# A change to a kernel

A Trainium2 kernel in raw Bass. Each change is traced through the code before it is run; then its result is given, and at the end why.

## The inputs

From the reference program:

~~~python
kernel_name = 'mk_pixart_resid_d2_seqx_r4_528a12'
~~~

The reference program's inputs, by name, type and shape:

~~~text
x: float32 [4, 512, 256]
ctx_1024: float32 [4, 64, 256]
condB_tau: float32 [4]
fside_BxS2_0: float32 [4, 64]
L0_xcond_Wq: float32 [256, 256]
L0_xcond_bq: float32 [256]
L0_xcond_Wk: float32 [256, 256]
L0_xcond_bk: float32 [256]
L0_xcond_Wv: float32 [256, 256]
L0_xcond_bv: float32 [256]
L0_xcond_Wo: float32 [256, 256]
L0_xcond_bo: float32 [256]
L0_ffn_W_r: float32 [256, 256]
L0_ffn_W_k: float32 [256, 256]
L0_ffn_W_v: float32 [256, 256]
L0_ffn_mu_r: float32 [256]
L0_ffn_mu_k: float32 [256]
L1_xcond_Wq: float32 [256, 256]
L1_xcond_bq: float32 [256]
L1_xcond_Wk: float32 [256, 256]
L1_xcond_bk: float32 [256]
L1_xcond_Wv: float32 [256, 256]
L1_xcond_bv: float32 [256]
L1_xcond_Wo: float32 [256, 256]
L1_xcond_bo: float32 [256]
L1_ffn_W1: float32 [8, 256, 1024]
L1_ffn_b1: float32 [8, 1024]
L1_ffn_W2: float32 [8, 1024, 256]
L1_ffn_b2: float32 [8, 256]
L1_ffn_Wr: float32 [256, 8]
L1_ffn_br: float32 [8]
~~~

## The kernel

This version passes the check below. Parts that the changes do not touch are left out, as marked.

~~~python
from contextlib import ExitStack
import concourse.bass as bass
from concourse import mybir
F32, BF16 = mybir.dt.float32, mybir.dt.bfloat16
I32, U32 = mybir.dt.int32, mybir.dt.uint32
ALU = mybir.AluOpType
ACT = mybir.ActivationFunctionType
AX_X = mybir.AxisListType.X
P = 128
B, L, S, D = 4, 512, 64, 256
H, E = 16, 16
C = D // P
JT = L // P
NT = B * JT
G = H // C
PAIRS = H // 2
VW = 2 * (E + 1)
X, FF = 8, 1024
KF = FF // P
EPS = 1e-5
REGION = B * L
SLOTS = (2 * B * L - X) // P + X
# ... lines 23 to 26 left out
PAIR = 2
TILES = PAIR * JT
HALVES = JT // 2
ATT = PAIR * JT
WK, WV, WQ, WO = (0, 1), (2, 3), (4, 5), (6, 7)
FR, FK, FV = 8, 9, 10
MATS = 11
FIRST_MATS = 5
# ... lines 35 to 56 stand in the diff
                out.append(("norm", 2 * l + 1, (n - 2 - first) // JT, (n - 2 - first) % JT))
            if n > first:
                out.append(("turn_out", n - 1))
            if n < last:
                out.extend([("scores", n + 1), ("shift", n + 1), ("exp", n + 1)])
            else:
                out.extend(between.get(-1, []))
            out.append(("values", n))
            if n > first:
                out.append(("project", n - 1))
            out.extend(between.get(n - first, []))
# ... lines 68 to 85 stand in the diff
    out.extend([("choose", 1, part) for part in range(3)] + [("ranks", 1), ("choose", 1, 3), ("places", 1)])
    out.extend(("scatter", 1, j) for j in range(JT))
# ... lines 88 to 94 stand in the diff
    def value(self, i, k):
        return i * self.per + k
def build(nc, x_in, ctx_in, tau_in, mats_in, cols_in, vecs_in, w1_in, w2_in, wr_in, out):
    routed = nc.dram_tensor("routed_rows", (ROWS, RW), F32, kind="Internal").ap()
    stack = ExitStack()
    with stack:
# ... lines 101 to 104 left out
        def sem(name):
            return stack.enter_context(nc.semaphore(name))
        def signal(name, per):
            return Signal(sem(name), per)
        EW = C * FF + KF * D
        EARLY = 4
        experts = sb("experts", [P, X * EW])
# ... lines 112 to 125 left out
        keys = lent(2 * C, B * S)
# ... lines 127 to 132 left out
        def mat(m, c):
            return mats[:, m * C + c, :]
        x = sb("x", [P, NT, D])
        rows3 = sb("rows3", [3, VECS], BF16)
        xn = sb("xn", [P, TILES, RW])
        probs = sb("probs", [P, H * S])
# ... lines 139 to 145 stand in the diff
        ones3 = ones[0:3, :]
        quarter = sb("quarter", [3, P], BF16)
        mask = sb("mask", [P, G])
        cols = sb("cols", [P, COLS])
# ... lines 150 to 153 left out
        fstat = sb("fstat", [P, TILES, 6])
        mv = sb("mv", [P, TILES, 2])
        veps = sb("veps", [P, TILES])
        rstd = sb("rstd", [P, TILES])
        fstat0 = sb("fstat0", [P, NT, 6])
# ... lines 159 to 169 left out
        token = sb("token", [P, NT])
        count = sb("count", [P, X])
        where_ = sb("where", [P, 2, TILES], U32)
        vecs = sb("vecs", [P, VECW])
# ... lines 174 to 183 stand in the diff
        slot_w = sb("slot_w", [P, SLOTS, 3])
        slot_tok = sb("slot_tok", [P, 1], U32)
        iota_s = sb("iota_s", [P, SLOTS])
        ge = probs[:, 0:SLOTS * X].rearrange("p (s e) -> p s e", e=X)
# ... lines 188 to 192 left out
        slot_exp = sb("slot_exp", [1, SLOTS], I32)
        ps_t = [pb("ps_t0", 512), pb("ps_t1", 512)]
        ps_s = pb("ps_s", 1024)
        ps_p = pb("ps_p", 1024)
        ps_o = pb("ps_o", 512)
        ps_w = pb("ps_w", 512)
        ld_ctx, ld_mats, ld_more, ld_small, ld_vecs = (sem(n) for n in ("ld_ctx", "ld_mats", "ld_more", "ld_small", "ld_vecs"))
        ld_wr = sem("ld_wr")
        ld_x = [sem(f"ld_x{i}") for i in range(B // PAIR)]
        ld_rows3, ld_fill, ld_early, ld_late, ld_last = (sem(n) for n in ("ld_rows3", "ld_fill", "ld_early", "ld_late", "ld_last"))
        mv0_ready, rstd0_ready = sem("mv0_ready"), sem("rstd0_ready")
        const_ready = sem("const_ready")
        const_step = sem("const_step")
        split_ready = sem("split_ready")
# ... lines 207 to 213 stand in the diff
        rstd_ready = signal("rstd_ready", 24)
        xn_ready = signal("xn_ready", 32)
        turned = signal("turned", len(TURN))
        turn_read = signal("turn_read", len(TURN))
# ... lines 218 to 222 left out
        exp_done = signal("exp_done", 2 * ATT * C)
        pt_done = signal("pt_done", 2 * ATT * C)
        pt_out = signal("pt_out", 2 * ATT * C)
# ... lines 226 to 232 stand in the diff
        key_done = signal("key_done", PAIR * C)
        relu_done = signal("relu_done", PAIR * C)
        kact_done = signal("kact_done", PAIR * C)
# ... lines 236 to 241 stand in the diff
        gexp_done = signal("gexp_done", PAIR)
        chosen_done = signal("chosen_done", PAIR)
        packed_done = signal("packed_done", PAIR)
        rows_free = [sem(f"rows_free{g}") for g in range(PAIR)]
        scattered = [signal(f"scattered{g}", 16 * 2 * JT) for g in range(PAIR)]
        passed = sem("passed")
        xout = sem("xout")
        tab_step = sem("tab_step")
        tables = sem("tables")
        xg_loaded = sem("xg_loaded")
# ... lines 252 to 262 stand in the diff
        added = sem("added")
        PRE_KEYS = 2 * C * B
        PRE_VALS = 2 * B * 2
        def mixed(w, g, c):
            return (qT, kbd)[w][:, g, c, :]
        def kact(g, c):
            return xnT[:, g, c, 1:L + 1]
        def gate_of(g, half):
            return qT[:, g, half, :]
# ... lines 272 to 275 left out
        def load_expert(eng, e, done):
            at = e * EW
            eng.dma_start(experts[:, at:at + C * FF].rearrange("p (c f) -> p c f", c=C),
                          w1_in[e].rearrange("(c p) f -> p c f", p=P)).then_inc(done, 16)
            eng.dma_start(experts[:, at + C * FF:at + EW].rearrange("p (k d) -> p k d", k=KF),
                          w2_in[e].rearrange("(k p) d -> p k d", p=P)).then_inc(done, 16)
        block = stack.enter_context(nc.Block())
        @block.sync
        def _(sp):
            sp.dma_start(ctxT, ctx_in.rearrange("(c p) (b s) -> p c b s", p=P, b=B)).then_inc(ld_ctx, 16)
            src = mats_in.rearrange("m (c p) n -> p (m c) n", p=P)
            x_tiles = x_in.rearrange("(t p) d -> p t d", p=P)
            sp.dma_start(x[:, 0:TILES, :], x_tiles[:, 0:TILES, :]).then_inc(ld_x[0], 16)
            sp.dma_start(mats[:, 0:FIRST_MATS * C, :], src[:, 0:FIRST_MATS * C, :]).then_inc(ld_mats, 16)
            sp.dma_start(mats[:, FIRST_MATS * C:, :], src[:, FIRST_MATS * C:, :]).then_inc(ld_more, 16)
            sp.dma_start(x[:, TILES:NT, :], x_tiles[:, TILES:NT, :]).then_inc(ld_x[1], 16)
            sp.wait_ge(split_ready, 3)
            for i in range(3):
                sp.dma_start(rows3[i:i + 1, :].rearrange("o (p k) -> o p k", k=VECW), vpart[:, i, :]).then_inc(ld_rows3, 16)
# ... lines 295 to 299 left out
            def write_out(i):
                sp.wait_ge(x_done.sem, x_done.value(i, x_done.per))
                sp.dma_start(out[0:B * L, :].rearrange("(t p) d -> p t d", p=P)[:, bass.ds(i * TILES, TILES), :],
                             x[:, bass.ds(i * TILES, TILES), :]).then_inc(xout, 16)
            with sp.Fori(0, B // PAIR - 1) as i:
                write_out(i)
                for g in range(PAIR):
                    sp.wait_ge(scattered[g].sem, scattered[g].value(i, scattered[g].per))
                    sp.sem_inc(rows_free[g], 1)
# ... lines 309 to 311 left out
            sp.wait_ge(tables, 2)
            for done_ in scattered:
                sp.wait_ge(done_.sem, B // PAIR * done_.per)
            def load_slot(s):
                row = sp.value_load(slot_row[0:1, bass.ds(s, 1)], min_val=0, max_val=ROWS - P)
                sp.dma_start(xg, routed[bass.ds(row, P), :]).then_inc(xg_loaded, 16)
# ... lines 318 to 327 left out
        def _(pool):
            fill = empty[:, :]
            pool.memset(fill, 0.0).then_inc(const_step, 1)
# ... lines 331 to 333 left out
            pool.memset(ident[:, :], 0.0).then_inc(const_step, 1)
# ... lines 335 to 358 left out
            for i in range(B // PAIR):
                at = slice(i * TILES, (i + 1) * TILES)
# ... lines 361 to 365 left out
            with pool.Fori(0, B // PAIR) as i:
                def norm(k, g, j):
# ... lines 368 to 396 left out
            with pool.Fori(0, SLOTS) as s:
                pool.wait_ge(tok_out, s + 1)
                pool.sem_inc(passed, 1)
                pool.indirect_dma_start(out=out, out_offset=bass.IndirectOffsetOnAxis(ap=slot_tok[:, 0:1], axis=0),
                                        in_=ysb[:, :], in_offset=None, compute_op=ALU.add).then_inc(added, 16)
                pool.wait_ge(added, 16 * s + 16)
                pool.sem_inc(ysb_free, 1)
        @block.scalar
        def _(act):
            act.dma_start(vecs[:, :], vecs_in.rearrange("(p k) -> p k", k=VECW)).then_inc(ld_vecs, 16)
            act.dma_start(cols[:, :], cols_in).then_inc(ld_small, 16)
# ... lines 408 to 410 left out
            act.dma_start(out[B * L:B * L + P, :], empty[:, 0:D]).then_inc(xout, 16)
            act.wait_ge(ld_small, 32)
            act.wait_ge(pre_step, 2 + 2 + TILES + 1)
            with act.Fori(0, B // PAIR) as i:
                def copy_turned(n, to, width):
                    act.wait_ge(turned.sem, turned.value(i, n + 1))
                    act.activation(to, ps_t[n % 2][:, 0:width], ACT.Copy).then_inc(turn_read.sem, 1)
                def turn(k, g, h):
# ... lines 419 to 421 left out
                def queries(l, g):
                    for c in range(C):
                        n = (PAIR * l + g) * C + c + 1
                        act.wait_ge(q_done.sem, q_done.value(i, n))
                        act.activation(qT[:, g, c, :], (ps_w, ps_o)[c][:, :], ACT.Identity,
                                       bias=cols[:, BQ[l] + c:BQ[l] + c + 1]).then_inc(q_out.sem, 1)
                def exp(n):
# ... lines 429 to 434 left out
                def turn_probs(n):
                    for c in range(C):
# ... lines 437 to 439 left out
                        act.activation(probsT[:, c * PAIRS // C:(c + 1) * PAIRS // C, :].rearrange("p a t -> p (a t)"),
                                       ps_p[:, c * 512:(c + 1) * 512], ACT.Copy).then_inc(pt_out.sem, 1)
                def before(g):
                    act.wait_ge(turn_read.sem, turn_read.value(i, TURN["turn", 1, g, HALVES - 1] + 1))
# ... lines 444 to 447 left out
                def key(g):
                    for c in range(C):
                        act.wait_ge(key_done.sem, key_done.value(i, g * C + c + 1))
                        if c == 0:
                            act.wait_ge(mixk_done.sem, mixk_done.value(i, (g + 1) * C))
                            act.wait_ge(mixr_done.sem, mixr_done.value(i, (g + 1) * C))
                        act.activation(kact(g, c), ps_s[:, c * L:(c + 1) * L], ACT.Relu).then_inc(relu_done.sem, 1)
                def gate(g):
                    for half in range(2):
                        act.wait_ge(rg_done.sem, rg_done.value(i, g * 2 + half + 1))
                        act.activation(gate_of(g, half), ps_p[:, half * 512:(half + 1) * 512], ACT.Tanh,
                                       scale=0.5).then_inc(gate_done.sem, 1)
                def logits(g):
                    copy_turned(TURN["logits", g], r8[:, g, 10].rearrange("p t e -> p (t e)"), JT * X)
                def choose(g, part):
# ... lines 463 to 470 left out
                stage_of({"turn": turn, "turn_out": turn_out, "queries": queries, "exp": exp, "turn_probs": turn_probs,
                          "before": before, "key": key, "gate": gate, "logits": logits, "choose": choose,
                          "ranks": ranked})
# ... lines 474 to 496 stand in the diff
            pe.wait_ge(ld_mats, 16)
            n = 0
            for l in range(2):
                for c in range(C):
                    bank = (ps_w, ps_o)[n % 2]
                    if n >= 2:
                        pe.wait_ge(pre_ev, B * (n - 1))
                    for k in range(C):
                        mm = pe.matmul(bank[:, 0:B * S], mat(WK[l], k)[:, c * P:(c + 1) * P], ctxT[:, k, :, 0:S],
                                       start=(k == 0), stop=(k == C - 1))
                    mm.then_inc(pre_mm, 1)
# ... lines 508 to 511 left out
            for l in range(2):
                for b in range(B):
                    bank = (ps_w, ps_o)[m % 2]
                    pe.wait_ge(pre_ev, PRE_KEYS - B + B * m if m < 2 else PRE_KEYS + 2 * (m - 1))
                    for k in range(C):
                        pe.matmul(bank[:, 0:D], ctxT[:, k, b, :], mat(WV[l], k), start=(k == 0), stop=False)
                    pe.matmul(bank[:, 0:D], ones3, rows3[:, BV[l]:BV[l] + D], start=False, stop=True).then_inc(pre_mm, 1)
# ... lines 519 to 522 left out
            with pe.Fori(0, B // PAIR) as i:
                frees = {}
                def wait_free(bank):
                    if bank in frees:
                        signal_, n = frees[bank]
                        pe.wait_ge(signal_.sem, signal_.value(i, n))
# ... lines 529 to 532 left out
                def transposed(n, tiles):
                    bank = turn_bank(n)
                    for c in range(C):
                        for m, tile in enumerate(tiles):
                            at = (c * len(tiles) + m) * P
                            mm = pe.transpose(bank[:, at:at + P], tile[:, c * P:(c + 1) * P], ident[:, :])
                    mm.then_inc(turned.sem, 1)
                def turn(k, g, h):
                    pe.wait_ge(xn_ready.sem, xn_ready.value(i, k * TILES + g * JT + 2 * h + 2))
                    transposed(TURN["turn", k, g, h], [xn[:, g * JT + 2 * h + m, 0:D] for m in range(2)])
                def queries(l, g):
                    pe.wait_ge(turn_read.sem, turn_read.value(i, TURN["turn", 2 * l, g, HALVES - 1] + 1))
                    for c in range(C):
                        n = (PAIR * l + g) * C + c + 1
                        wait_free("wo"[c])
                        for k in range(C):
                            mm = pe.matmul((ps_w, ps_o)[c][:, :], mat(WQ[l], k)[:, c * P:(c + 1) * P],
                                           xnT[:, g, k, 1:L + 1], start=(k == 0), stop=(k == C - 1))
                        mm.then_inc(q_done.sem, 1)
                        frees["wo"[c]] = (q_out, n)
                def scores(n):
# ... lines 554 to 567 left out
                def turn_probs(n):
                    if n == ATT:
                        pe.wait_ge(gate_done.sem, gate_done.value(i, PAIR * 2))
                    for c in range(C):
# ... lines 572 to 574 left out
                        for a in range(c * PAIRS // C, (c + 1) * PAIRS // C):
                            mm = pe.transpose(ps_p[:, a * P:(a + 1) * P], probs[:, a * P:(a + 1) * P], ident[:, :])
                        mm.then_inc(pt_done.sem, 1)
                def values(n):
                    l, g = n // ATT, n % ATT // JT
                    wait_free("o")
                    for a in range(PAIRS):
                        if a % (PAIRS // C) == 0:
                            pe.wait_ge(pt_out.sem, pt_out.value(i, n * C + a // (PAIRS // C) + 1))
                        mm = pe.matmul(ps_o[:, a * VW:(a + 1) * VW], probsT[:, a, :],
                                       vbd[:, bass.ds((i * PAIR + g) * PAIRS + (l * B * PAIRS + a), 1), :].rearrange("p a w -> p (a w)"),
                                       start=True, stop=True)
                    mm.then_inc(pv_done.sem, 1)
                    frees["o"] = (on_done, n + 1)
# ... lines 589 to 591 left out
                def project(n):
                    l = n // ATT
                    pe.wait_ge(turn_read.sem, turn_read.value(i, TURN["turn_out", n] + 1))
                    wait_free("w")
# ... lines 596 to 602 stand in the diff
                        pe.wait_ge(sub_done.sem, sub_done.value(i, ATT * C))
                    else:
                        pe.wait_ge(relu_done.sem, relu_done.value(i, g * C))
                    for c in range(C):
                        for k in range(C):
                            mm = pe.matmul(ps_s[:, c * L:(c + 1) * L], mat(FK, k)[:, c * P:(c + 1) * P], mixed(0, g, k),
                                           start=(k == 0), stop=(k == C - 1))
                        mm.then_inc(key_done.sem, 1)
                def gate(g):
                    pe.wait_ge(mixr_done.sem, mixr_done.value(i, (g + 1) * C))
                    if g == 0:
                        pe.wait_ge(pt_out.sem, pt_out.value(i, ATT * C))
                    else:
                        pe.wait_ge(gate_done.sem, gate_done.value(i, g * 2))
                    for j in range(JT):
                        for k in range(C):
                            mm = pe.matmul(ps_p[:, j * D:(j + 1) * D], mixed(1, g, k)[:, j * P:(j + 1) * P], mat(FR, k),
# ... lines 620 to 634 stand in the diff
                    pe.wait_ge(turn_read.sem, turn_read.value(i, TURN["turn", 3, g, HALVES - 1] + 1))
                    for t in range(JT):
                        to = bank[:, t * X:(t + 1) * X]
                        for k in range(C):
                            pe.matmul(to, xnT[:, g, k, 1 + t * P:1 + (t + 1) * P], wr[:, k, :], start=(k == 0), stop=False)
                        mm = pe.matmul(to, ones3, rows3[:, BR:BR + X], start=False, stop=True)
                    mm.then_inc(turned.sem, 1)
# ... lines 642 to 644 left out
                    picks = chosen[:, g * JT:(g + 1) * JT, :].rearrange("p t e -> p (t e)")
                    pe.matmul(bank[:, 0:JT * X], tri[:, :], picks, start=True, stop=True)
                    pe.matmul(bank[:, JT * X:2 * JT * X], ones[:, :], picks, start=True, stop=True).then_inc(turned.sem, 1)
# ... lines 648 to 723 stand in the diff
            def step(ins):
                done[0] += 1
                ins.then_inc(pre_step, 1)
                dve.wait_ge(pre_step, done[0])
            dve.memset(vbd[:, :, :], 0.0).then_inc(pre_step, 1)
            dve.memset(count[:, :], 0.0).then_inc(pre_step, 1)
# ... lines 730 to 735 left out
            dve.wait_ge(split_ready, 2)
            step(dve.tensor_tensor(vres[:, 1, :], vres[:, 0, :], vpart[:, 1, :], ALU.subtract))
            dve.tensor_copy(vpart[:, 2, :], vres[:, 1, :]).then_inc(split_ready, 1)
# ... lines 739 to 746 stand in the diff
            statistics_of(0)
            dve.wait_ge(ld_small, 32)
            step(dve.tensor_scalar(omu[:, :], cols[:, MU_R:MU_R + 4], -1.0, 1.0, ALU.mult, ALU.add))
            step(dve.tensor_scalar(tau[:, :], tau[:, :], 1.0 / E ** 0.5, None, ALU.mult))
            n = 0
            for l in range(2):
                for c in range(C):
                    dve.wait_ge(pre_mm, n + 1)
                    for b in range(B):
# ... lines 756 to 761 stand in the diff
                    for q in range(2):
                        half = slice(q * S, (q + 1) * S)
                        at = (l * B + b) * PAIRS
                        to = vbd[half, at:at + PAIRS, q * (E + 1):q * (E + 1) + E]
# ... lines 766 to 773 stand in the diff
            dve.wait_ge(const_ready, 11)
            dve.wait_ge(rstd0_ready, B // PAIR)
            links = [0]
            def mark(ins):
                links[0] += 1
                ins.then_inc(dve_step.sem, 1)
                return links[0]
            def link(b, ins):
                n = mark(ins)
                dve.wait_ge(dve_step.sem, dve_step.value(b, n))
            with dve.Fori(0, B // PAIR) as i:
                links[0] = 0
                def tile_of(t):
                    return x[:, bass.ds(i * TILES + t, 1), :].rearrange("p t d -> p (t d)")
                def statistics(t):
                    dve.sem_inc(passed, 1)
                    link(i, dve.bn_stats(fstat[:, t, :], tile_of(t)))
                    dve.sem_inc(passed, 1)
                    dve.bn_aggr(mv[:, t, :], fstat[:, t, :]).then_inc(mv_ready.sem, 1)
                def norm(k, g, j):
# ... lines 794 to 797 left out
                    else:
                        n = (k - 1) * TILES + t + 1
                        dve.wait_ge(mv_ready.sem, mv_ready.value(i, n))
                        dve.wait_ge(rstd_ready.sem, rstd_ready.value(i, n))
                        mean, scale = mv[:, t, 0:1], rstd[:, t:t + 1]
                    dve.tensor_scalar(xn[:, t, 0:D], tile_of(t), mean, scale, ALU.subtract, ALU.mult).then_inc(xn_ready.sem, 1)
                def shift(n):
                    for c in range(C):
                        dve.wait_ge(s_done.sem, s_done.value(i, n * C + c + 1))
                        scores = ps_s[:, c * 512:(c + 1) * 512].rearrange("p (h s) -> p h s", h=G)
# ... lines 808 to 813 left out
                def values(n):
                    dve.wait_ge(pv_done.sem, pv_done.value(i, n + 1))
                    sums = ps_o[:, 0:PAIRS * VW].rearrange("p (h w) -> p h w", h=H)
                    link(i, dve.reciprocal(rsum[:, :], sums[:, :, E]))
                    dve.tensor_tensor(onorm[:, :].rearrange("p (h e) -> p h e", h=H), sums[:, :, 0:E],
                                      rsum[:, :].unsqueeze(2).to_broadcast([P, H, E]), ALU.mult).then_inc(on_done.sem, 1)
                def project(n):
# ... lines 821 to 827 stand in the diff
                        dve.wait_ge(prev_done.sem, prev_done.value(i, (g * 2 + w) * C + c + 1))
                        mu = (MU_K, MU_R)[w] + c
# ... lines 830 to 849 stand in the diff
                    return a.unsqueeze(1).to_broadcast([P, JT, X])
                def pick(g, p, top, first, hot, t1, t2):
                    link(i, dve.tensor_reduce(r1[:, g, top], r8[:, g, p], AX_X, ALU.max))
# ... lines 853 to 857 left out
                def choose(g, part):
# ... lines 859 to 871 left out
                    elif part == 2:
                        pick(g, 6, 5, 8, 7, 4, 5)
                        dve.tensor_tensor(chosen[:, mine, :], r8[:, g, 3], r8[:, g, 7], ALU.add).then_inc(chosen_done.sem, 1)
# ... lines 875 to 883 left out
                def places(g):
# ... lines 885 to 889 left out
                    for k in range(2):
                        link(i, dve.tensor_tensor(r8[:, g, 4 + k], r8[:, g, 9], r8[:, g, 3 + 4 * k], ALU.mult))
                        link(i, dve.tensor_reduce(r1[:, g, 3 + k], r8[:, g, 4 + k], AX_X, ALU.add))
# ... lines 893 to 899 stand in the diff
                done[0] += 1
                ins.then_inc(tab_step, 1)
                dve.wait_ge(tab_step, done[0])
# ... lines 903 to 920 left out
            dve.tensor_scalar(slot_row[:, :], st[0:1, 3, :], float(P), None, ALU.mult).then_inc(tables, 1)
            dve.tensor_copy(slot_exp[:, :], st[0:1, 4, :]).then_inc(tables, 1)
            dve.sem_inc(ps_y_free, 1)
            dve.sem_inc(ysb_free, 1)
            def column(a, s, k):
                return a[:, bass.ds(s, 1), k:k + 1].rearrange("p s w -> p (s w)")
            def take(s, n_loaded):
# ... lines 928 to 938 stand in the diff
                dve.wait_ge(wi_out, s + 1)
                expert = st[:, 4, bass.ds(s, 1)]
                for k, (col, test) in enumerate([(0, ALU.is_equal), (1, ALU.not_equal)]):
                    dve.tensor_scalar(column(slot_w, s, k), column(slot_cols, s, FIRST - D), expert,
                                      column(slot_cols, s, col), test, ALU.mult).then_inc(tab_step, 1)
                dve.wait_ge(tab_step, SLOT_STEPS * s + (TABS + 2))
                dve.tensor_tensor(column(slot_w, s, 2), column(slot_w, s, 0), column(slot_w, s, 1), ALU.add).then_inc(tab_step, 1)
# ... lines 946 to 964 stand in the diff
    from concourse.bass_utils import run_bass_kernel_spmd
    def get(name):
        return np.ascontiguousarray(inputs[name])
    ctx = get("ctx_1024").transpose(2, 0, 1)
    ctx = np.ascontiguousarray(np.concatenate([ctx, ctx], axis=2)).reshape(D, B * 2 * S)
# ... lines 970 to 978 stand in the diff
        "in_x": get("x").reshape(B * L, D), "in_ctx": ctx, "in_tau": get("condB_tau"), "in_mats": mats, "in_cols": cols,
        "in_vecs": vecs, "in_w1": get("L1_ffn_W1"), "in_w2": get("L1_ffn_W2"), "in_wr": get("L1_ffn_Wr"),
    }
    nc = bacc.Bacc("TRN2", target_bir_lowering=False, num_devices=1)
    args = [nc.dram_tensor(n, a.shape, mybir.dt.from_np(a.dtype), kind="ExternalInput").ap() for n, a in arrays.items()]
    args.append(nc.dram_tensor("out_x", (B * L + P, D), F32, kind="ExternalOutput").ap())
# ... lines 985 to 987 left out
~~~

## The check

Each version is built for the chip and then run in the instruction-level simulator with its race detector on. The run must end, and the outputs must be finite and agree with the reference within bounds. A version can fail by a data race, a semaphore race, a deadlock, NaN or inf, wrong values, a read of memory that it has not written, or a refusal by the build. The simulator fills memory that was never written with NaN and refuses most reads of bytes that still belong to an earlier tile. The race detector takes semaphore waits and drains, with what follows from them, as order. Queue order serves between TensorE's matmuls and transposes, except in the row-tile case below; on another engine it does not order a compute instruction's write after an earlier compute instruction's read, whatever the distance. It also counts as data races, when nothing orders them, two engines on one PSUM bank and 32-partition quadrant, reads included; two matmuls from different row tiles of one tiling mode into one bank and quadrant; and two Pool instructions in which different Q7 cores both read or both write the same 16 partitions, the cores being counted from each operand's start partition. A wait on an engine's compute instruction covers its earlier compute instructions. Most reads of SBUF or PSUM bytes last written under another tensor's name are refused, padding included.

## Change 1, to the kernel above

~~~diff
--- before.py
+++ after.py
@@ -35,22 +35,22 @@
 DELTA = 0
 BO = (B * S, B * S + D)
 BV = (BO[1] + D, BO[1] + 2 * D)
-B1 = BV[1] + D
-B2 = B1 + X * FF
+B2 = BV[1] + D
 BR = B2 + X * D
 VECW = -(-(BR + X) // P)
 VECS = VECW * P
 BQ, BK, MU_R, MU_K = (0, 4), (2, 6), 8, 10
-COLS = 12
+B1 = 12
+COLS = B1 + X * KF
 def order_of_stages():
     out = []
     def turns(k, g):
         return [("turn", k, g, h) for h in range(HALVES)]
     def norms(k, g):
         return [("norm", k, g, j) for j in range(JT)]
-    def attention(l, start, between):
+    def attention(l, early, start, between):
         first, last = l * ATT, (l + 1) * ATT - 1
-        out.extend([("scores", first), ("shift", first), ("exp", first)] + start)
+        out.extend([("scores", first), ("shift", first)] + early + [("exp", first)] + start)
         for n in range(first, last + 1):
             out.append(("turn_probs", n))
             if n > first + 1:
@@ -68,18 +68,12 @@
         out.extend([("turn_out", last)] + between.get(ATT, []) + [("project", last)])
         out.extend(("norm", 2 * l + 1, PAIR - 1, j) for j in (JT - 2, JT - 1))
     out.extend(norms(0, 0) + turns(0, 0) + [("queries", 0, 0), ("keys", 0, 0), ("keys", 0, 1)] + norms(0, 1))
-    attention(0, turns(0, 1) + [("queries", 0, 1)],
+    attention(0, turns(0, 1), [("queries", 0, 1)],
               {JT: [("turn", 1, 0, 0)], JT + 1: [("turn", 1, 0, 1), ("before", 0)], JT + 2: [("mix", 0, 0), ("mix", 0, 1)],
-               -1: [("key", 0)], ATT: [("gate", 0)]})
-    out.extend([("value", 0, 0), ("value", 0, 1)] + turns(1, 1) + [("before", 1), ("mix", 1, 0), ("value", 0, 2), ("value", 0, 3)])
-    out.extend([("mix", 1, 1)] + norms(2, 0) + turns(2, 0) + [("key", 1), ("keys", 1, 0), ("queries", 1, 0), ("gate", 1)])
-    fill = []
-    for j in range(JT):
-        fill.append(("value", 1, j))
-        if j:
-            fill.append(("norm", 2, 1, j - 1))
-    fill.append(("norm", 2, 1, JT - 1))
-    attention(1, fill, {0: [("keys", 1, 1), ("turn", 2, 1, 0)], 1: [("turn", 2, 1, 1), ("queries", 1, 1)],
+               -1: [("key", 0), ("square", 0)], ATT: [("gate", 0)]})
+    out.extend([("value", 0, 0)] + turns(1, 1) + [("before", 1), ("mix", 1, 0), ("value", 0, 1), ("key", 1), ("mix", 1, 1)])
+    out.extend(norms(2, 0) + [("square", 1)] + turns(2, 0) + [("keys", 1, 0), ("queries", 1, 0), ("gate", 1)])
+    attention(1, [], [("value", 1, 0), ("norm", 2, 1, 0), ("norm", 2, 1, 1), ("value", 1, 1), ("norm", 2, 1, 2), ("norm", 2, 1, 3)], {0: [("keys", 1, 1), ("turn", 2, 1, 0)], 1: [("turn", 2, 1, 1), ("queries", 1, 1)],
                         JT: [("turn", 3, 0, 0)], JT + 1: [("turn", 3, 0, 1), ("logits", 0), ("choose", 0, 0)],
                         JT + 2: [("choose", 0, 1)], JT + 3: [("choose", 0, 2)], ATT: [("ranks", 0), ("choose", 0, 3)]})
     out.extend(turns(3, 1) + [("places", 0), ("logits", 1)] + [("scatter", 0, j) for j in range(JT)])
@@ -88,7 +82,10 @@
     return out
 ORDER = order_of_stages()
 TURN = {s: n for n, s in enumerate(x for x in ORDER if x[0] in ("turn", "turn_out", "logits", "ranks"))}
-ADDED = {s: n for n, s in enumerate(x for x in ORDER if x[0] in ("project", "value"))}
+ADDED = {}
+for s in ORDER:
+    if s[0] in ("project", "value"):
+        ADDED[s] = max(ADDED.values(), default=0) + {"project": 1, "value": 2}[s[0]]
 class Signal:
     def __init__(self, sem, per):
         self.sem, self.per = sem, per
@@ -139,7 +136,7 @@
         probsT = sb("probsT", [P, PAIRS, P])
         onorm = sb("onorm", [P, D])
         oT = sb("oT", [P, 2, C, P])
-        gated = oT[:, 0, :, :].rearrange("p c t -> p (c t)")
+        gated = [oT[:, m, :, :].rearrange("p c t -> p (c t)") for m in range(2)]
         ident = sb("ident", [P, P])
         tri = sb("tri", [P, P], BF16)
         ones = sb("ones", [P, P], BF16)
@@ -174,10 +171,15 @@
         vres = sb("vres", [P, 2, VECW])
         vpart = sb("vpart", [P, 3, VECW], BF16)
         ctxT = probs[:, :].rearrange("p (c b s) -> p c b s", c=C, b=B)
+        QUARTERS = 4
+        QK = KF // QUARTERS
+        def hidden_chunk(k):
+            q, at = k // QK, k % QK * P
+            return (ps_s, ps_p)[q // 2][:, q % 2 * 512 + at:q % 2 * 512 + at + P]
         xg = xn[:, 0, :]
         xgT = oT[:, 0, :, :]
-        hid = probs
         hidT = probsT
+        w1s = x[:, 0:C * FF // D, :].rearrange("p t d -> p (t d)").rearrange("p (c f) -> p c f", c=C)
         ysb = onorm
         empty = sb("empty", [P, RW])
         slot_cols = sb("slot_cols", [P, SLOTS, RW - D])
@@ -207,7 +209,7 @@
         pre_step = sem("pre_step")
         pre_mm = sem("pre_mm")
         pre_ev = sem("pre_ev")
-        DVE_STEPS = 152
+        DVE_STEPS = 144
         dve_step = signal("dve_step", DVE_STEPS)
         pool_step = signal("pool_step", 24)
         mv_ready = signal("mv_ready", 24)
@@ -226,7 +228,7 @@
         pv_done = signal("pv_done", 2 * ATT)
         on_done = signal("on_done", 2 * ATT)
         pr_done = signal("pr_done", 2 * ATT)
-        x_done = signal("x_done", len(ADDED))
+        x_done = signal("x_done", max(ADDED.values()))
         prev_done = signal("prev_done", PAIR * 2 * C)
         mixk_done = signal("mixk_done", PAIR * C)
         mixr_done = signal("mixr_done", PAIR * C)
@@ -236,6 +238,7 @@
         rg_done = signal("rg_done", PAIR * 2)
         gate_done = signal("gate_done", PAIR * 2)
         val_done = signal("val_done", PAIR * JT)
+        gated_done = signal("gated_done", PAIR * JT)
         lsub_done = signal("lsub_done", PAIR)
         lexp_done = signal("lexp_done", PAIR)
         gap_done = signal("gap_done", PAIR)
@@ -252,11 +255,10 @@
         wi_out = sem("wi_out")
         xt_done = sem("xt_done")
         xt_out = sem("xt_out")
+        w1_ready = sem("w1_ready")
         hid_done = sem("hid_done")
         gelu_done = sem("gelu_done")
-        ht_done = sem("ht_done")
-        ht_out = sem("ht_out")
-        y_done = sem("y_done")
+        y_part = sem("y_part")
         ps_y_free = sem("ps_y_free")
         tok_out = sem("tok_out")
         ysb_free = sem("ysb_free")
@@ -474,23 +476,23 @@
             def xgT_out(n_done):
                 act.wait_ge(xt_done, n_done)
                 act.activation(xgT, ps_t[0][:, 0:D].rearrange("p (c t) -> p c t", c=C), ACT.Copy).then_inc(xt_out, 1)
-            def gelu(s, half):
-                act.wait_ge(hid_done, 2 * s + half + 1)
-                act.activation(hid[:, half * 512:(half + 1) * 512], ps_s[:, half * 512:(half + 1) * 512],
-                               ACT.Gelu).then_inc(gelu_done, 1)
+            def gelu(s, first=False):
+                e = act.value_load(slot_exp[0:1, bass.ds(s, 1)], min_val=0, max_val=X - 1)
+                for k in range(KF):
+                    if k % QK == 0:
+                        act.wait_ge(hid_done, QUARTERS * s + (k // QK + 1))
+                    if not first:
+                        act.wait_ge(y_part, KF * s + (k + 1 - KF))
+                    act.activation(hidT[:, k, :], hidden_chunk(k), ACT.Gelu,
+                                   bias=cols[:, bass.ds(e * KF + (B1 + k), 1)]).then_inc(gelu_done, 1)
+            act.wait_ge(tables, 2)
             xgT_out(1)
-            gelu(0, 0)
-            gelu(0, 1)
             xgT_out(2)
+            gelu(0, first=True)
             with act.Fori(0, SLOTS - 2) as s:
-                act.wait_ge(hid_done, 2 * s + 3)
-                act.wait_ge(ht_done, s + 1)
-                gelu(s + 1, 0)
-                gelu(s + 1, 1)
                 xgT_out(s + 3)
-            act.wait_ge(ht_done, SLOTS - 1)
-            gelu(SLOTS - 1, 0)
-            gelu(SLOTS - 1, 1)
+                gelu(s + 1)
+            gelu(SLOTS - 1)
         @block.tensor
         def _(pe):
             pe.wait_ge(ld_ctx, 16)
@@ -596,7 +598,7 @@
                     for k in range(C):
                         pe.matmul(ps_w[:, 0:D], oT[:, n % 2, k, :], mat(WO[l], k), start=(k == 0), stop=False)
                     pe.matmul(ps_w[:, 0:D], ones3, rows3[:, BO[l]:BO[l] + D], start=False, stop=True).then_inc(pr_done.sem, 1)
-                    frees["w"] = (x_done, ADDED["project", n] + 1)
+                    frees["w"] = (x_done, ADDED["project", n])
                 def key(g):
                     pe.wait_ge(mixk_done.sem, mixk_done.value(i, (g + 1) * C))
                     if g == 0:
@@ -620,15 +622,17 @@
                                            start=(k == 0), stop=(k == C - 1))
                         if j % 2:
                             mm.then_inc(rg_done.sem, 1)
-                def value(g, j):
-                    if j == 0:
+                def value(g, h):
+                    if h == 0:
                         pe.wait_ge(kact_done.sem, kact_done.value(i, (g + 1) * C))
-                    wait_free("wo"[j % 2])
-                    for k in range(C):
-                        mm = pe.matmul((ps_w, ps_o)[j % 2][:, 0:D], kact(g, k)[:, j * P:(j + 1) * P], mat(FV, k),
-                                       start=(k == 0), stop=(k == C - 1))
-                    mm.then_inc(val_done.sem, 1)
-                    frees["wo"[j % 2]] = (x_done, ADDED["value", g, j] + 1)
+                    for m in range(2):
+                        j = 2 * h + m
+                        wait_free("wo"[m])
+                        for k in range(C):
+                            mm = pe.matmul((ps_w, ps_o)[m][:, 0:D], kact(g, k)[:, j * P:(j + 1) * P], mat(FV, k),
+                                           start=(k == 0), stop=(k == C - 1))
+                        mm.then_inc(val_done.sem, 1)
+                        frees["wo"[m]] = (gated_done, g * JT + j + 1)
                 def logits(g):
                     n = TURN["logits", g]
                     bank = turn_bank(n)
@@ -648,76 +652,51 @@
                 stage_of({"turn": turn, "queries": queries, "scores": scores, "turn_probs": turn_probs, "values": values,
                           "turn_out": turn_out, "project": project, "key": key, "gate": gate, "value": value,
                           "logits": logits, "ranks": ranked})
-            def expert_of(s):
-                return pe.value_load(slot_exp[0:1, bass.ds(s, 1)], min_val=0, max_val=X - 1)
             def rows_transposed(n_loaded):
                 pe.wait_ge(xg_loaded, n_loaded)
                 for c in range(C):
                     mm = pe.transpose(ps_t[0][:, c * P:(c + 1) * P], xg[:, c * P:(c + 1) * P], ident[:, :])
                 mm.then_inc(xt_done, 1)
-            def hidden(e, half):
-                to = ps_s[:, half * 512:(half + 1) * 512]
-                pe.matmul(to, ones3, rows3[:, bass.ds(e * FF + (B1 + half * 512), 512)], start=True, stop=False)
-                for c in range(C):
-                    mm = pe.matmul(to, xgT[:, c, :], experts[:, bass.ds(e * EW + (c * FF + half * 512), 512)],
-                                   start=False, stop=(c == C - 1))
-                mm.then_inc(hid_done, 1)
-            def hidden_transposed():
+            def hidden(s):
+                pe.wait_ge(xt_out, s + 1)
                 for k in range(KF):
-                    mm = pe.transpose(ps_p[:, k * P:(k + 1) * P], hid[:, k * P:(k + 1) * P], ident[:, :])
-                mm.then_inc(ht_done, 1)
-            def result(e):
+                    if k % QK == 0:
+                        pe.wait_ge(w1_ready, QUARTERS * s + (k // QK + 1))
+                        if not (isinstance(s, int) and s == 0):
+                            pe.wait_ge(gelu_done, KF * s + (k + QK - KF))
+                    for c in range(C):
+                        mm = pe.matmul(hidden_chunk(k), w1s[:, c, k * P:(k + 1) * P], xgT[:, c, :],
+                                       start=(c == 0), stop=(c == C - 1))
+                    if k % QK == QK - 1:
+                        mm.then_inc(hid_done, 1)
+            def result(s):
+                e = pe.value_load(slot_exp[0:1, bass.ds(s, 1)], min_val=0, max_val=X - 1)
+                pe.wait_ge(ps_y_free, s + 1)
                 pe.matmul(ps_w[:, 0:D], ones3, rows3[:, bass.ds(e * D + B2, D)], start=True, stop=False)
                 for k in range(KF):
-                    mm = pe.matmul(ps_w[:, 0:D], hidT[:, k, :], experts[:, bass.ds(e * EW + (C * FF + k * D), D)],
-                                   start=False, stop=(k == KF - 1))
-                mm.then_inc(y_done, 1)
+                    pe.wait_ge(gelu_done, KF * s + (k + 1))
+                    pe.matmul(ps_w[:, 0:D], hidT[:, k, :], experts[:, bass.ds(e * EW + (C * FF + k * D), D)],
+                              start=False, stop=(k == KF - 1)).then_inc(y_part, 1)
             pe.wait_ge(tables, 2)
             rows_transposed(16)
-            pe.wait_ge(ld_early, 32 * EARLY)
-            pe.wait_ge(xt_out, 1)
-            first = expert_of(0)
-            hidden(first, 0)
-            hidden(first, 1)
+            hidden(0)
             rows_transposed(32)
             def steady(s):
-                nxt = expert_of(s + 1)
-                pe.wait_ge(gelu_done, 2 * s + 1)
-                pe.wait_ge(xt_out, s + 2)
-                hidden(nxt, 0)
-                pe.wait_ge(gelu_done, 2 * s + 2)
-                hidden_transposed()
-                hidden(nxt, 1)
-                own = expert_of(s)
+                hidden(s + 1)
                 rows_transposed(16 * s + 48)
-                pe.wait_ge(ht_out, 2 * s + 2)
-                pe.wait_ge(ps_y_free, s + 1)
-                result(own)
-            with pe.Fori(0, EARLY - 1) as s:
+                result(s)
+            pe.wait_ge(ld_early, 32 * EARLY)
+            with pe.Fori(0, EARLY) as s:
                 steady(s)
             pe.wait_ge(ld_late, 32 * (X - 1 - EARLY))
-            with pe.Fori(EARLY - 1, X - 2) as s:
+            with pe.Fori(EARLY, X - 1) as s:
                 steady(s)
             pe.wait_ge(ld_last, 32)
-            with pe.Fori(X - 2, SLOTS - 2) as s:
+            with pe.Fori(X - 1, SLOTS - 2) as s:
                 steady(s)
-            nxt = expert_of(SLOTS - 1)
-            pe.wait_ge(gelu_done, 2 * SLOTS - 3)
-            pe.wait_ge(xt_out, SLOTS)
-            hidden(nxt, 0)
-            pe.wait_ge(gelu_done, 2 * SLOTS - 2)
-            hidden_transposed()
-            hidden(nxt, 1)
-            own = expert_of(SLOTS - 2)
-            pe.wait_ge(ht_out, 2 * SLOTS - 2)
-            pe.wait_ge(ps_y_free, SLOTS - 1)
-            result(own)
-            pe.wait_ge(gelu_done, 2 * SLOTS)
-            hidden_transposed()
-            own = expert_of(SLOTS - 1)
-            pe.wait_ge(ht_out, 2 * SLOTS)
-            pe.wait_ge(ps_y_free, SLOTS)
-            result(own)
+            hidden(SLOTS - 1)
+            result(SLOTS - 2)
+            result(SLOTS - 1)
         @block.vector
         def _(dve):
             done = [0]
@@ -739,8 +718,12 @@
             def statistics_of(i):
                 dve.wait_ge(ld_x[i], 16)
                 for t in range(i * TILES, (i + 1) * TILES):
-                    dve.bn_stats(fstat0[:, t, :], x[:, t, :]).then_inc(pre_step, 1)
-                done[0] += TILES
+                    tile_statistics(t)
+                aggregate(i)
+            def tile_statistics(t):
+                dve.bn_stats(fstat0[:, t, :], x[:, t, :]).then_inc(pre_step, 1)
+                done[0] += 1
+            def aggregate(i):
                 dve.wait_ge(pre_step, done[0])
                 for t in range(i * TILES, (i + 1) * TILES):
                     dve.bn_aggr(mv0[:, t, :], fstat0[:, t, :]).then_inc(mv0_ready, 1)
@@ -756,6 +739,8 @@
                         dve.tensor_scalar(keys[:, l * C + c, b * S:(b + 1) * S], (ps_w, ps_o)[n % 2][:, b * S:(b + 1) * S],
                                           cols[:, BK[l] + c:BK[l] + c + 1], tau[:, b:b + 1], ALU.add, ALU.mult).then_inc(pre_ev, 1)
                     n += 1
+            assert NT == TILES + 2 * B
+            dve.wait_ge(ld_x[1], 16)
             for l in range(2):
                 for b in range(B):
                     dve.wait_ge(pre_mm, n + 1)
@@ -766,8 +751,8 @@
                         frm = (ps_w, ps_o)[n % 2][half, 0:D].rearrange("s (a q d) -> s a q d", q=2, d=E)[:, :, q, :]
                         dve.tensor_copy(to, frm).then_inc(pre_ev, 1)
                     n += 1
-            for i in range(1, B // PAIR):
-                statistics_of(i)
+                    tile_statistics(TILES + l * B + b)
+            aggregate(1)
             for q in range(2):
                 col = q * (E + 1) + E
                 step(dve.memset(vbd[q * S:(q + 1) * S, :, col:col + 1], 1.0))
@@ -821,7 +806,7 @@
                     t = n % ATT
                     dve.wait_ge(pr_done.sem, pr_done.value(i, n + 1))
                     dve.tensor_tensor(tile_of(t), tile_of(t), ps_w[:, 0:D], ALU.add).then_inc(x_done.sem, 1)
-                    dve.wait_ge(x_done.sem, x_done.value(i, ADDED["project", n] + 1))
+                    dve.wait_ge(x_done.sem, x_done.value(i, ADDED["project", n]))
                     statistics(t)
                 def mix(g, w):
                     for c in range(C):
@@ -830,20 +815,29 @@
                         dve.scalar_tensor_tensor(out=mixed(w, g, c), in0=xnT[:, g, c, 1:L + 1], scalar=cols[:, mu:mu + 1],
                                                  in1=mixed(w, g, c), op0=ALU.mult, op1=ALU.add).then_inc(
                                                      (mixk_done, mixr_done)[w].sem, 1)
-                def key(g):
+                def square(g):
                     for c in range(C):
                         dve.wait_ge(relu_done.sem, relu_done.value(i, g * C + c + 1))
                         dve.tensor_tensor(kact(g, c), kact(g, c), kact(g, c), ALU.mult).then_inc(kact_done.sem, 1)
-                def value(g, j):
-                    t = g * JT + j
-                    dve.wait_ge(val_done.sem, val_done.value(i, t + 1))
-                    dve.wait_ge(gate_done.sem, gate_done.value(i, g * 2 + j // 2 + 1))
-                    link(i, dve.scalar_tensor_tensor(out=gated, in0=gate_of(g, j // 2)[:, j % 2 * D:(j % 2 + 1) * D], scalar=1.0,
-                                                     in1=(ps_w, ps_o)[j % 2][:, 0:D], op0=ALU.add, op1=ALU.mult))
-                    dve.scalar_tensor_tensor(out=tile_of(t), in0=gated, scalar=0.5, in1=tile_of(t),
-                                             op0=ALU.mult, op1=ALU.add).then_inc(x_done.sem, 1)
-                    dve.wait_ge(x_done.sem, x_done.value(i, ADDED["value", g, j] + 1))
-                    statistics(t)
+                def value(g, h):
+                    dve.wait_ge(gate_done.sem, gate_done.value(i, g * 2 + h + 1))
+                    tiles = [g * JT + 2 * h + m for m in range(2)]
+                    for m, t in enumerate(tiles):
+                        dve.wait_ge(val_done.sem, val_done.value(i, t + 1))
+                        dve.scalar_tensor_tensor(out=gated[m], in0=gate_of(g, h)[:, m * D:(m + 1) * D], scalar=1.0,
+                                                 in1=(ps_w, ps_o)[m][:, 0:D], op0=ALU.add, op1=ALU.mult).then_inc(gated_done.sem, 1)
+                    for m, t in enumerate(tiles):
+                        dve.wait_ge(gated_done.sem, gated_done.value(i, t + 1))
+                        dve.scalar_tensor_tensor(out=tile_of(t), in0=gated[m], scalar=0.5, in1=tile_of(t),
+                                                 op0=ALU.mult, op1=ALU.add).then_inc(x_done.sem, 1)
+                    for m, t in enumerate(tiles):
+                        dve.wait_ge(x_done.sem, x_done.value(i, ADDED["value", g, h] + (m - 1)))
+                        dve.sem_inc(passed, 1)
+                        n = mark(dve.bn_stats(fstat[:, t, :], tile_of(t)))
+                    for m, t in enumerate(tiles):
+                        dve.wait_ge(dve_step.sem, dve_step.value(i, n + (m - 1)))
+                        dve.sem_inc(passed, 1)
+                        dve.bn_aggr(mv[:, t, :], fstat[:, t, :]).then_inc(mv_ready.sem, 1)
                 def spread(a):
                     return a.unsqueeze(2).to_broadcast([P, JT, X])
                 def along(a):
@@ -893,7 +887,7 @@
                         link(i, dve.tensor_copy(where_[:, k, g * JT:(g + 1) * JT], r1[:, g, 3 + k]))
                     dve.sem_inc(packed_done.sem, 1)
                 stage_of({"norm": norm, "shift": shift, "values": values, "project": project,
-                          "mix": mix, "key": key, "value": value, "choose": choose, "places": places})
+                          "mix": mix, "square": square, "value": value, "choose": choose, "places": places})
                 assert links[0] == DVE_STEPS, links[0]
             done[0] = 0
             def tstep(ins):
@@ -928,11 +922,14 @@
                 dve.wait_ge(xg_loaded, n_loaded)
                 dve.tensor_copy(slot_cols[:, bass.ds(s, 1), :].rearrange("p s w -> p (s w)"),
                                 xg[:, D:RW]).then_inc(wi_out, 1)
-            def copy_hidden(s):
-                dve.wait_ge(ht_done, s + 1)
-                for half in range(2):
-                    dve.tensor_copy(hidT[:, 4 * half:4 * half + 4, :].rearrange("p k t -> p (k t)"),
-                                    ps_p[:, half * 512:(half + 1) * 512]).then_inc(ht_out, 1)
+            def copy_first_matrix(s):
+                e = dve.value_load(slot_exp[0:1, bass.ds(s, 1)], min_val=0, max_val=X - 1)
+                for q in range(QUARTERS):
+                    if not (isinstance(s, int) and s == 0):
+                        dve.wait_ge(hid_done, QUARTERS * s + (q + 1 - QUARTERS))
+                    at = q * QK * P
+                    frm = experts[:, bass.ds(e * EW, C * FF)].rearrange("p (c f) -> p c f", c=C)
+                    dve.tensor_copy(w1s[:, :, at:at + QK * P], frm[:, :, at:at + QK * P]).then_inc(w1_ready, 1)
             TABS = done[0]
             SLOT_STEPS = 4
             def weigh(s):
@@ -946,19 +943,31 @@
                 dve.wait_ge(ysb_free, s + 1)
                 dve.tensor_copy(slot_tok[:, :], column(slot_cols, s, TOKEN - D)).then_inc(tab_step, 1)
                 dve.wait_ge(tab_step, SLOT_STEPS * s + (TABS + 4))
-                dve.wait_ge(y_done, s + 1)
+                dve.wait_ge(y_part, KF * s + KF)
                 dve.tensor_scalar(ysb[:, :], ps_w[:, 0:D], column(slot_w, s, 2), None, ALU.mult).then_inc(ps_y_free, 1)
                 dve.wait_ge(ps_y_free, s + 2)
                 dve.sem_inc(tok_out, 1)
+            dve.wait_ge(tables, 2)
+            dve.wait_ge(xout, 16 * (B // PAIR + 1))
+            dve.wait_ge(ld_early, 32 * EARLY)
+            copy_first_matrix(0)
             take(0, 16)
             take(1, 32)
-            with dve.Fori(0, SLOTS - 2) as s:
-                copy_hidden(s)
+            copy_first_matrix(1)
+            def steady(s):
+                take(s + 2, 16 * s + 48)
+                copy_first_matrix(s + 2)
                 weigh(s)
-                take(s + 2, 16 * s + 48)
-            for s in (SLOTS - 2, SLOTS - 1):
-                copy_hidden(s)
-                weigh(s)
+            with dve.Fori(0, EARLY - 2) as s:
+                steady(s)
+            dve.wait_ge(ld_late, 32 * (X - 1 - EARLY))
+            with dve.Fori(EARLY - 2, X - 3) as s:
+                steady(s)
+            dve.wait_ge(ld_last, 32)
+            with dve.Fori(X - 3, SLOTS - 2) as s:
+                steady(s)
+            weigh(SLOTS - 2)
+            weigh(SLOTS - 1)
 def kernel(**inputs):
     import numpy as np
     import concourse.bacc as bacc
@@ -970,9 +979,9 @@
     names = ["L0_xcond_Wk", "L1_xcond_Wk", "L0_xcond_Wv", "L1_xcond_Wv", "L0_xcond_Wq", "L1_xcond_Wq", "L0_xcond_Wo",
              "L1_xcond_Wo", "L0_ffn_W_r", "L0_ffn_W_k", "L0_ffn_W_v"]
     mats = np.ascontiguousarray(np.stack([get(n).T for n in names]))
-    by_col = ["L0_xcond_bq", "L0_xcond_bk", "L1_xcond_bq", "L1_xcond_bk", "L0_ffn_mu_r", "L0_ffn_mu_k"]
-    cols = np.ascontiguousarray(np.concatenate([get(n).reshape(C, P) for n in by_col]).T)
-    by_row = ["fside_BxS2_0", "L0_xcond_bo", "L1_xcond_bo", "L0_xcond_bv", "L1_xcond_bv", "L1_ffn_b1", "L1_ffn_b2", "L1_ffn_br"]
+    by_col = ["L0_xcond_bq", "L0_xcond_bk", "L1_xcond_bq", "L1_xcond_bk", "L0_ffn_mu_r", "L0_ffn_mu_k", "L1_ffn_b1"]
+    cols = np.ascontiguousarray(np.concatenate([get(n).reshape(-1, P) for n in by_col]).T)
+    by_row = ["fside_BxS2_0", "L0_xcond_bo", "L1_xcond_bo", "L0_xcond_bv", "L1_xcond_bv", "L1_ffn_b2", "L1_ffn_br"]
     vecs = np.concatenate([get(n).reshape(-1) for n in by_row])
     vecs = np.concatenate([vecs, np.zeros(VECS - vecs.size, vecs.dtype)])
     arrays = {
~~~

### Trace

1. Hunks in order.
 - Constants: `B1` leaves the row vector and becomes column 12 of `cols`; `COLS = 76`, `VECW = 27`.
 - `order_of_stages`: `turns(0, 1)` goes before `exp`; DVE "key" becomes "square"; `value` handles two tiles.
 - `ADDED` becomes a cumulative count; `gated` becomes two buffers in `oT`.
 - Aliases: `hidden_chunk` in `ps_s`/`ps_p`, `w1s` over `x[:, 0:8, :]`; `hid` goes.
 - Semaphores: `DVE_STEPS = 144`, `gated_done`, `w1_ready` and `y_part` added; `ht_done`, `ht_out`, `y_done` removed.
 - ACT `gelu`, PE `value`, `hidden`, `result`, and the expert loops.
 - DVE statistics split, `value`, `copy_first_matrix`, `steady`; host arrays.

2. Constants. B2 = 1024+256 = 1280, BR = 3328, BR+8 = 3336, VECW = 27, VECS = 3456. The `by_row` list drops b1 at exactly that place. `cols` gets six vectors of two columns (12), then b1 reshaped to 64 rows of 128: row e*8+k holds b1[e, k*128:]. `gelu` reads `e * KF + (B1 + k)`, the same index. `cols` grows 256 bytes and row storage shrinks, so space closes.

3. `ADDED` and `x_done`. Sixteen projects add 1 and four values add 2: 24, the old length. Is the offset right? `ADDED["project", n]` already counts its own increment, and both printed uses drop `+ 1`. In `value`, `ADDED + (m - 1)` gives first and second. `write_out` waits for the per-trip total of 24. Consistent.

4. `DVE_STEPS`. Eight tiles each used a link for `gated` and one for `bn_stats`; now only a `mark` for `bn_stats`. 152 - 8 = 144, matching the assert.

5. Statistics preamble. `tile_statistics(TILES + l * B + b)` covers tiles 8 to 15, after `dve.wait_ge(ld_x[1], 16)`. SP issues that load before its `split_ready` wait, so no cycle. `aggregate(1)` waits on `done[0]`. ACT's threshold 2+2+8+1 = 13 lies before the moved increments, so it keeps its meaning.

6. DVE `value`, same-engine hazards. First trip, value(0,0): two products write `gated[0]` and `gated[1]`, counts 1 and 2; each sum waits `gated_done` t+1; then each tile's x_done is awaited before its `bn_stats`. Could value(0,1) overwrite `gated` while an earlier sum reads it? The second x_done wait covers both sums. `dve_step` n-1 and n guard the two `bn_aggr`. Last trip: value(1,1) uses counts 15 and 16, in ORDER order.

7. `gated` against `oT` on ACT and PE. Before value(0,0), DVE has run project(7), whose `pr_done` covers PE reads of both halves. Afterwards ACT's turn_out(8) needs `turned`, which comes from PE reading `onorm` of values(8), and DVE runs values(8) after value(1,1). Ordered.

8. `ps_w`/`ps_o` reuse. PE value waits on project or `on_done`, later on `gated_done`, which fires when DVE has read that bank. queries(1,0) then waits on counts 3 and 4. ps_w and ps_o are separate banks, so PE on one and DVE on the other do not collide.

9. New order around key(1). PE key(1) comes before mix(1,1) in the list; can that lock? PE needs mixk_done 4 from mix(1,0), earlier on DVE than value(0,1). ACT key(1) waits mixr_done 4 from mix(1,1), which on DVE follows value(0,1) and needs only `prev_done`. PE value(0,1) precedes key(1). No cycle. square(1) waits relu_done and PE value(1,0) waits kact_done 4, both earlier in their engines' lists. ACT turn(2,0) overwrites kact(0) only after PE transposes queued behind value(0,1). queries(1,0) overwrites gate data in `qT[:, 0]` only after norms(2,0), whose mv_ready comes from value(0,1).

10. `early`. ACT copies turn(0,1) before exp(0). PE scores(0) precedes those transposes, whose norms sit before shift(0). Nothing waits on exp(0) meanwhile.

11. mv_ready order is t = 0..7 in the value stages: counts 9 to 16, as `(k - 1) * TILES + t + 1` expects. The Pool code for rstd is left out.

12. `w1s` storage. Eight tiles of 256 fp32 is 2048 = C*FF. Tiles 0 to 7 were sent out by write_out(0). DVE waits xout 48: pad DMA 16 plus two write-outs, the second presumably in lines 309 to 311, left out. The name stays `x`, so no foreign-name read.

13. `w1_ready`/`hid_done`. Slot 0: four copies give 1..4; PE waits 1..4. copy(1) quarter q waits hid_done q+1, the last read of those 256 columns. Slot 38: PE waits 153..156. Both the read and the overwrite are ordered. Is the matmul right? w1s is [d, f] stationary and xgT is [d, t] moving, giving [f, t] in PSUM, which is the layout `hidT` needs; bias per partition f is correct.

14. PSUM in the expert phase. Chunks 2q and 2q+1 share one bank. The second chunk's `start` clears the whole bank's bits, as the Trainium skill's PSUM page says, but the first chunk has finished accumulating, and data stays. ACT reads only after both (hid_done). PE rewrites for slot s after gelu_done 8(s-1)+k+2, both chunks read. No shared-bank access. Slot 0's first use: xt_out 1 covers older ACT reads, and `tables` 2 covers DVE's.

15. `hidT`, `xgT`, `ps_t[0]`. gelu(1) chunk k waits y_part k+1, PE's read in result(0); gelu(0) waits hid_done, covering PE's old reads of `probsT`. xgT_out(2) waits xt_done 2, issued after hidden(0). PE rewrites ps_t[0] only after hidden waited xt_out.

16. Deadlock run. PE: hidden(1) needs copy(1) and gelu(0); rows 48 needs wi_out 2; result(0) needs gelu(0). ACT: xgT_out(3), then gelu(1) on y_part 1..8. DVE: take(2), copy(2) on hid_done 8, weigh(0) on y_part 8. PE steady(1): hidden(2) waits gelu(1), which waits only on result(0). Last: PE trip s = 36 does hidden(37), rows 624, result(36); ACT does xgT_out(39), gelu(37), gelu(38); PE hidden(38), result(37), result(38). Counts meet.

17. Expert loads. DVE copies 0..3 under ld_early, 4..6 under ld_late, 7 on under ld_last; PE results split the same way. The old code held the same expert-at-most-slot split.

18. `tab_step`: `weigh` still adds 4 per slot and the new copies add none. `value_load` on ACT and DVE follows tables 2. The register-offset bias column resembles the existing `st[:, 4, bass.ds(s, 1)]` scalar.

19. Weighing. No printed line leaves an access unordered or a count unmet. The riskiest new access is DVE overwriting `x` as `w1s`, closed by the xout 48 wait first and by `hid_done` per quarter after that. The remaining risk lies in left-out Pool and SP lines. The forecast is a pass.

Verdict before the run: it passes the check (chance of passing: 82 in 100).

### Result

The version passed the check.

## Why change 1 passed

A near version failed with a data race:

~~~text
PsumBankConflict: PSUM bank conflict (core 0): PE WRITE(ps_s) and the earlier Activation READ(ps_s) both use PSUM bank 2, partitions 0-31, and nothing orders them: the earlier instruction is Activation instruction #267 and engine PE is only synchronized with Activation instructions through #265.
Prior Instruction I-1099 : ACT Activation out=[dt.float32@probsT_set+384:[[1024, 128], [1, 128]]] in=[dt.float32@ps_s_set+384:[[1024, 128], [1, 128]], dt.float32@cols_set:R[Activation_tmp_1097][[76, 128], [1, 1]], 1, 0] func=ActivationFunctionType.Gelu  update:S[gelu_done]++1
[cut]
~~~

From that version to this one:

~~~diff
--- before.py
+++ after.py
@@ -174,4 +174,7 @@
         QUARTERS = 4
         QK = KF // QUARTERS
+        def hidden_chunk(k):
+            q, at = k // QK, k % QK * P
+            return (ps_s, ps_p)[q // 2][:, q % 2 * 512 + at:q % 2 * 512 + at + P]
         xg = xn[:, 0, :]
         xgT = oT[:, 0, :, :]
@@ -481,5 +484,5 @@
                     if not first:
                         act.wait_ge(y_part, KF * s + (k + 1 - KF))
-                    act.activation(hidT[:, k, :], ps_s[:, k * P:(k + 1) * P], ACT.Gelu,
+                    act.activation(hidT[:, k, :], hidden_chunk(k), ACT.Gelu,
                                    bias=cols[:, bass.ds(e * KF + (B1 + k), 1)]).then_inc(gelu_done, 1)
             act.wait_ge(tables, 2)
@@ -663,5 +666,5 @@
                             pe.wait_ge(gelu_done, KF * s + (k + QK - KF))
                     for c in range(C):
-                        mm = pe.matmul(ps_s[:, k * P:(k + 1) * P], w1s[:, c, k * P:(k + 1) * P], xgT[:, c, :],
+                        mm = pe.matmul(hidden_chunk(k), w1s[:, c, k * P:(k + 1) * P], xgT[:, c, :],
                                        start=(c == 0), stop=(c == C - 1))
                     if k % QK == QK - 1:
~~~

The easiest place to break was a PSUM bank shared by two quarters of the hidden chunks. PE `hidden(s)` rewrites a quarter after `pe.wait_ge(gelu_done, KF * s + (k + QK - KF))`. At k = 0 this is 8(s-1)+2, so only the previous slot's chunks 0 and 1 are known to be read.

The near version used `ps_s[:, k * P:(k + 1) * P]`, which puts chunks 0 to 3 in one 512-column bank. Its message names an Activation read at `ps_s_set+384`, which is chunk 3, as instruction #267, with PE synchronized only through #265. Two reads back is chunk 1, exactly what the k = 0 wait covers. The PE operand is cut, so the write is likely chunk 0 or 1.

`hidden_chunk` returns `(ps_s, ps_p)[q // 2]` at `q % 2 * 512 + at`. Chunks 0 and 1 take the first bank of `ps_s`, 2 and 3 its second, 4 to 7 the two banks of `ps_p`. The unchanged wait then covers every earlier read of the bank being written. In the other direction, `hid_done` rises after both chunks of a bank, so `gelu` reads none that PE is still writing.

The deciding rule is the Trainium skill's PSUM page: two engines may not touch one bank and 32-partition quadrant at once, whatever the columns. The message applies it. The page reports this as a hardware error; neither version's chip behaviour was run.

The trace in hindsight. The forecast was right. Step 14 decided it: one bank per quarter, and a rewrite only after `gelu_done` 8(s-1)+k+2.

Step 16 is false where it says gelu(1) "waits only on result(0)": `gelu` also has `act.wait_ge(hid_done, QUARTERS * s + (k // QK + 1))`, values 5 to 8 for slot 1. PE hidden(1) supplies them before result(0), so no cycle follows.

Step 12's second write-out, step 11's Pool code and step 16's "rows 48 needs wi_out 2" rest on left-out lines. The pass shows that, in the simulator, the order of the `x` overwrite and the loads held.

To carry over. When work on one PSUM tensor is split into pieces with finer semaphore counts, check that each wait covers every other-engine access to the whole bank and quadrant, not just the columns being rewritten.
